# Transformer decoder layer with self-attention, cross-attention and a block-quantised gated feed-forward

A Trainium2 kernel in raw Bass, and a series of changes to it. Each change is traced through the code, then its result is given.

The kernel runs a first block for self-attention over 16 batches of 112 tokens, a short block that computes normalisation factors, and a last block for cross-attention and a gated feed-forward with block-scaled quantisation. In the last block each engine walks its own queue in rounds `n`, with the batches `new`, `now` and `old` at different stages. For each key chunk of 125 the tensor engine puts mask penalties and query-key products into the four banks of `scores`, the vector engine takes maxima and sums over heads, the scalar engine writes exponentials to `ex2`, and the Pool engine normalises them before the tensor engine multiplies them with `v`. Counting semaphores in `s` order the engines: most waits name a total computed from the batch, the chunk, the half or the tile pair, and `wide_uses` counts the uses of the shared `wide` banks. Finished rows go by DMA into `xt`, where pairs of 128-row tiles pass through the feed-forward and are stored.

## The inputs

The reference program's inputs, by name, type and shape:

~~~text
x: float32 [16, 112, 256]
ctx_1024: float32 [16, 375, 256]
mask_Bx1xSxS2_if1: int32 [16, 1, 112, 375]
L0_attn_Wq: float32 [256, 256]
L0_attn_bq: float32 [256]
L0_attn_Wk: float32 [256, 256]
L0_attn_bk: float32 [256]
L0_attn_Wv: float32 [256, 256]
L0_attn_bv: float32 [256]
L0_attn_Wo: float32 [256, 256]
L0_xattn_Wq: float32 [256, 256]
L0_xattn_bq: float32 [256]
L0_xattn_Wk: float32 [256, 256]
L0_xattn_bk: float32 [256]
L0_xattn_Wv: float32 [256, 256]
L0_xattn_bv: float32 [256]
L0_xattn_Wo: float32 [256, 256]
L0_xattn_bo: float32 [256]
L0_ffn_gate_w: float32 [1024, 256]
L0_ffn_up_w: float32 [1024, 256]
L0_ffn_down_w: float32 [256, 1024]
L0_ffn_s_in: float32 [1]
L0_ffn_s_in_down: float32 [1]
~~~

## The kernel

This version passes the check below. Parts that the changes do not touch are left out, as marked.

~~~python
from contextlib import ExitStack
import concourse.bass as bass
from concourse import mybir
FP32, BF16, I32 = mybir.dt.float32, mybir.dt.bfloat16, mybir.dt.int32
RMAX = bass.bass_isa.ReduceOp.max
ALU, ACT, AX = mybir.AluOpType, mybir.ActivationFunctionType, mybir.AxisListType
B, TOK, D = 16, 112, 256
H, DH = 16, 16
KEYS = 375
NKC, KP = 3, 125
FF = 1024
P = 128
NE = D // P
HM = H // NE
NPAIR = H // 2
BLK = 16
NT = B * TOK // P
NEG_SELF = -1.0e9
PEN = -(2.0 ** 100)
EPS = 1e-5
HALF = TOK // 2
SCALE = DH ** -0.5
# ... lines 23 to 27 left out
    def __init__(self):
        self.n = 0
    def value(self):
        return self.n
class Links(Count):
    def __init__(self, eng, sem):
        super().__init__()
        self.eng, self.sem = eng, sem
    def __call__(self, ins):
        self.n += 1
        ins.then_inc(self.sem, 1)
        self.eng.wait_ge(self.sem, self.value())
def wait(eng, sem, value):
    if isinstance(value, int) and value <= 0:
        return
    eng.wait_ge(sem, value)
def decoder_layer(nc, x, ctx_in, mask, a_wq, a_bq, a_wk, a_bk, a_wv, a_bv, a_wo,
                  c_wq, c_bq, c_wk, c_bk, c_wv, c_bv, c_wo, c_bo,
                  w_gate, w_up, w_down, s_in, s_in_down, out):
    with ExitStack() as stack:
        attention = ExitStack()
        def sb(name, shape, dt=FP32):
            return attention.enter_context(nc.sbuf_tensor(name, shape, dt))
        def keep(name, shape, dt=FP32):
            return stack.enter_context(nc.sbuf_tensor(name, shape, dt))
        def sem(name):
            return stack.enter_context(nc.semaphore(name))
# ... lines 55 to 62 left out
        all_stats = sb("all_stats", [TOK, B, 6])
        stats = all_stats[:, 0:2]
        rstd = sb("rstd", [TOK, B, 1])
        identf = sb("identf", [P, P])
        own2 = sb("own2", [P, 2])
        cq, ck, cv, cwo = (sb(n, [P, NE, D]) for n in ("cq", "ck", "cv", "cwo"))
        cbq, cbk = (sb(n, [P, NE]) for n in ("cbq", "cbk"))
        cbv, cbo = sb("cbv", [KP, D]), sb("cbo", [TOK, D])
        ctx_sb = sb("ctx_sb", [KP, 2, NKC, D])
        mask_sb = sb("mask_sb", [P, 2, 2, KEYS], I32)
        def two_heads(ap):
            return ap.rearrange("p (n s d) -> p n s d", s=2, d=DH)
        in_ctx, in_mask = [sem(f"in_ctx{r}") for r in range(2)], [sem(f"in_mask{r}") for r in range(2)]
        def load_context(sp, b, r):
            sp.dma_start(ctx_sb[:, r], ctx_in[b].rearrange("(p c) e -> p c e", c=NKC)).then_inc(in_ctx[r], 16)
        def load_mask(sp, b, r):
            halves = mask[b, 0].rearrange("(u t) k -> t u k", u=2)
            for n in range(2):
                sp.dma_start(mask_sb[64 * n:64 * n + HALF, r], halves).then_inc(in_mask[r], 16)
        one = ExitStack()
        def sa(name, shape, dt=FP32):
            return one.enter_context(nc.sbuf_tensor("a_" + name, shape, dt))
        def pa(name, shape, dt=FP32):
            return one.enter_context(nc.psum_tensor("a_" + name, shape, dt))
        raw = sa("raw", [P, 4, NE, D])
        wqT, wkT, wvT, woT = (sa(n, [P, NE, D]) for n in ("wqT", "wkT", "wvT", "woT"))
        raw_w = sa("raw_w", [P, 3, 2 * FF])
        abq, abk, abv = (sa(n, [P, NE]) for n in ("bq", "bk", "bv"))
# ... lines 91 to 100 left out
        WC = FF
        WBK = WC // BLK
# ... lines 103 to 118 left out
        XG = B // 4
        LAG, WFIRST, WN = 2, 6, 6
        def whole(ap):
            return ap.rearrange("(a p) e -> p a e", p=P)
        def weight_part(t, w, i):
            n, half = i // 2, i % 2
            return t[:, n, half * WC:(half + 1) * WC]
        def in_blocks(ap):
            return ap.rearrange("p (n s) -> p n s", s=BLK)
        def over_blocks(ap):
            return ap.unsqueeze(2).to_broadcast([P, WBK, BLK])
        with nc.Block() as block:
            @block.sync
            def _(sp):
                def load_x(g):
                    sp.dma_start(xs[:, g * XG:(g + 1) * XG, :], x[g * XG:(g + 1) * XG].rearrange("b t d -> t b d")
                                 ).then_inc(ld_x[g], 16)
                load_x(0)
                sp.dma_start(raw[:, 0], whole(a_wq)).then_inc(ld_w[0], 16)
                for g in range(1, 4):
                    load_x(g)
                sp.wait_ge(ld_b, 48)
                for n, w in enumerate((w_gate, w_up)):
                    sp.dma_start(raw_w[:, n].rearrange("p (n e) -> p n e", e=D),
                                 w.rearrange("(n p) e -> p n e", p=P)).then_inc(ld_f, 16)
                sp.dma_start(raw_w[:, 2].rearrange("p (n e) -> p n e", e=FF),
                             w_down.rearrange("(n p) e -> p n e", p=P)).then_inc(ld_f, 16)
                for dst, w in ((cq, c_wq), (ck, c_wk), (cv, c_wv), (cwo, c_wo)):
                    sp.dma_start(dst[:], whole(w)).then_inc(ld_c, 16)
                for dst, bias, rows in ((cbv, c_bv, KP), (cbo, c_bo, TOK)):
                    sp.dma_start(dst[:], bias.unsqueeze(0).to_broadcast([rows, D])).then_inc(ld_c, 16)
                with nc.allow_non_contiguous_dma(reason="biases, one value per partition"):
                    for dst, bias in ((cbq, c_bq), (cbk, c_bk)):
                        sp.dma_start(dst[:], bias.rearrange("(a p) -> p a", p=P)).then_inc(ld_c, 16)
                sp.wait_ge(s["zeroed"], 4)
                for b in range(2):
                    load_context(sp, b, b)
                    load_mask(sp, b, b)
                sp.wait_ge(ld_c, 16 * 8)
# ... lines 158 to 167 left out
                def chain(ins):
                    nonlocal made
                    made += 1
                    ins.then_inc(s["made"], 1)
                    pool.wait_ge(s["made"], made)
# ... lines 173 to 248 left out
                def shift(g):
                    dve.wait_ge(s["rstd"], g + 1)
                    part = mv[:, g * XG:(g + 1) * XG, 0]
                    dve.scalar_tensor_tensor(out=part, in0=part, scalar=-1.0, in1=rstd[:, g * XG:(g + 1) * XG, 0],
                                             op0=ALU.mult, op1=ALU.mult).then_inc(s["shift"], 1)
# ... lines 254 to 261 left out
                def row_max(b, u):
                    dve.wait_ge(s["s1_ps"], b + 1)
                    wait(dve, s["mT_ps"], b)
                    dve.tensor_reduce(mpad[:].rearrange("p g (j r) -> p j g r", r=32)[:, 2 * u:2 * u + 2, :, 2],
                                      s_ps[0:TOK, 2 * u:2 * u + 2, 0:4 * TOK].rearrange("p j (g k) -> p j g k", g=4),
                                      AX.X, ALU.max, negate=True).then_inc(s["max"], 1)
                def outputs(b):
                    dve.wait_ge(s["pv"], b + 1)
                    wait(dve, s["y_ps"], b)
                    link(dve.reciprocal(rden[:].rearrange("p c q -> p (c q)"), ho_ps[:, NE * TOK:2 * NE * TOK]))
                    dve.tensor_tensor(oT[:].rearrange("p c q -> p (c q)"), ho_ps[:, 0:NE * TOK],
                                      rden[:].rearrange("p c q -> p (c q)"), ALU.mult).then_inc(s["oT"], 1)
                def residual(b):
                    dve.wait_ge(s["y_ps"], b + 1)
                    dve.wait_ge(s["biased"], b + 1)
                    dve.tensor_tensor(xs[:, b, :], y_ps, xs[:, b, :], ALU.add).then_inc(s["y_read"], 1)
                    dve.wait_ge(s["y_read"], b + 1)
                    link(dve.bn_stats(stats[:, b % 2], xs[:, b, :]))
                    dve.bn_aggr(mv[:, b, :], stats[:, b % 2])
# ... lines 281 to 345 left out
                def normal(b):
                    act.wait_ge(s["shift"], b // XG + 1)
                    wait(act, s["xnT_ps"], b - 1)
                    act.activation(xn[:, b % 2], xs[:, b, :], ACT.Identity, bias=mv[:, b, 0:1],
                                   scale=rstd[:, b, 0:1]).then_inc(s["xn"], 1)
                def weight_copy(n, dst):
                    act.wait_ge(s["w_ps"], n + 1)
                    act.copy(dst[:].rearrange("p a b -> p (a b)"), s_ps[:, n]).then_inc(s["w_sb"], 1)
# ... lines 354 to 402 left out
            def _(pe):
                def weight_T(n):
                    pe.wait_ge(ld_w[n], 16)
                    for c in range(NE):
                        for a in range(NE):
                            o = (c * NE + a) * P
                            last = pe.transpose(s_ps[:, n, o:o + P], raw[:, n, a, c * P:(c + 1) * P], identf[:])
                    last.then_inc(s["w_ps"], 1)
# ... lines 411 to 456 left out
                def input_T(b):
                    pe.wait_ge(s["xn"], b + 1)
                    wait(pe, s["v"], b)
                    for c in range(NE):
                        last = pe.transpose(xv_ps[:, c * TOK:(c + 1) * TOK], xn[:, b % 2, c * P:(c + 1) * P],
                                            identf[0:TOK, 0:TOK])
                    last.then_inc(s["xnT_ps"], 1)
                def maxima_T(b):
                    pe.wait_ge(s["max"], 2 * b + 2)
                    wait(pe, s["y_read"], b - 1)
                    for g in range(4):
                        last = pe.transpose(mT_ps[:, g], mpad[:, g], identb[0:TOK, 0:TOK])
                    last.then_inc(s["mT_ps"], 1)
# ... lines 470 to 480 left out
                def project(b):
                    pe.wait_ge(s["oT"], b + 1)
                    wait(pe, s["mT"], min(b + 2, B))
                    for c in range(NE):
                        last = pe.matmul(y_ps, oT[:, c], woT[:, c, :], start=(c == 0), stop=(c == NE - 1))
                    last.then_inc(s["y_ps"], 1)
                def value(b):
                    for c in range(NE):
                        last = pe.matmul(v_ps, xnT[:, b % 2, c], wvT[:, c, :], start=(c == 0), stop=(c == NE - 1))
                    last.then_inc(s["v_ps"], 1)
                for t in range(B + LAG + 1):
                    b = t - LAG
# ... lines 493 to 523 left out
        def deviations(var_sem, pow_sem, shift_sem):
            with nc.Block() as block:
                @block.vector
                def _(dve):
                    dve.tensor_scalar(varp[:], mv[:, :, 1], EPS, None, ALU.add).then_inc(var_sem, 1)
                    dve.wait_ge(pow_sem, 1)
                    dve.scalar_tensor_tensor(out=mv[:, :, 0], in0=mv[:, :, 0], scalar=-1.0, in1=rstd[:, :, 0],
                                             op0=ALU.mult, op1=ALU.mult).then_inc(shift_sem, 1)
                @block.gpsimd
                def _(pool):
                    pool.wait_ge(var_sem, 1)
                    pool.tensor_tensor(rstd[:, :, 0], varp[:], minus_half[:], ALU.pow).then_inc(pow_sem, 1)
        deviations(sem("var2"), sem("rstd2"), sem("shift2"))
        NPT = NT // 2
        HC = 2 * FF
        HBK, XBK = HC // BLK, 2 * D // BLK
# ... lines 540 to 543 left out
        kT = sb("kT", [P, 2, NE, KEYS])
        v = sb("v", [P, 2, NKC, NPAIR, 3, DH])
        work = sb("work", [P, NKC * NPAIR * TOK * 2])
        ex2 = work[:].rearrange("p (k n t s) -> p k n t s", k=NKC, n=NPAIR, s=2)
        oT = sb("oT", [P, 2, NE, TOK])
        negmax = sb("negmax", [P, TOK], BF16)
        den = sb("den", [P, NKC, TOK])
        rden = sb("rden", [P, NKC, TOK])
        ctxT = sb("ctxT", [P, 2, NE, KEYS])
        pen = sb("pen", [P, 2, 2, NKC, KP], BF16)
        xt = sb("xt", [P, NT, D])
        x_stat, x_mv = sb("x_stat", [P, NT, 6]), sb("x_mv", [P, NT, 2])
        x_varp, x_rstd, x_shift_t, x_half = (sb(n, [P, NT]) for n in ("x_varp", "x_rstd", "x_sh", "x_half"))
        g6, rg = sb("g6", [P, 2]), sb("rg", [P, 2])
        g6_x = sb("g6_x", [P, XBK])
        rg_x = sb("rg_x", [P, XBK])
        x_unit, x_t = sb("x_unit", [P, 2 * D]), sb("x_t", [P, 2 * D])
        x_mag, x_r = sb("x_mag", [P, 2 * D], BF16), sb("x_r", [P, 2 * D], BF16)
        x_amax, x_sc, x_su, x_dq, x_inv = (sb("x_" + n, [P, XBK]) for n in ("amax", "sc", "su", "dq", "inv"))
        x_sm, x_sc8 = sb("x_sm", [P, XBK], BF16), sb("x_sc8", [P, XBK], BF16)
# ... lines 564 to 577 left out
        scores = attention.enter_context(nc.psum_tensor("scores", [P, 4, 512], FP32))
        head_out = attention.enter_context(nc.psum_tensor("head_out", [P, 512], FP32))
        small = attention.enter_context(nc.psum_tensor("small", [P, 512], FP32))
        wide = attention.enter_context(nc.psum_tensor("wide", [P, 2, 512], FP32))
# ... lines 582 to 586 left out
        def wT_ps(i):
            return scores[:, i % 4].bitcast(BF16)
        def weight_half(i):
            dst = (gateT, upT, downT)[i // 2][:].rearrange("p a b -> p (a b)")
            return dst[:, i % 2 * FF:(i % 2 + 1) * FF]
        def pair_output(h):
            c, j = h // 2 // 4, h // 2 % 4
            return head_out[32 * j:32 * j + 32, c * TOK:(c + 1) * TOK]
        def pair_values(rows, r, kc, h):
            return v[0:rows, r, kc, h // 2, h % 2:h % 2 + 2, :].rearrange("p s d -> p (s d)")
        def blocks(ap):
            return ap.rearrange("p (n s) -> p n s", s=BLK)
        def spread(ap, n):
            return ap.unsqueeze(2).to_broadcast([P, n, BLK])
# ... lines 601 to 608 left out
        def last_batch(p):
            return (2 * P * (p + 1) - 1) // TOK
        def pair_begun(n):
            return next((p for p in range(NPT - 1) if last_batch(p) + 2 == n), None)
        def in_turn(b):
            return (b, b % 2, b // 2) if 0 <= b < B else None
        WT = 6
        def values_read(b):
            return 3 * b + 3
        s = {n: sem("c_" + n) for n in (
            "xn", "biased", "pen", "xnT_ps", "small_read", "q_ps", "qz",
            "ctxT_ps", "wide_read", "k_ps", "v_ps", "s_ps", "max", "sm_ps", "exp", "rden", "prob",
            "pv", "oT", "y_ps", "x2", "wT_ps", "link_d", "link_p",
            "w_act", "w_dve", "consts", "x_var", "x_rstd", "x_shift", "x_norm", "x_amax", "x_dq", "x_inv", "x_t", "x_mag", "x_sum", "x_r", "x_q",
            "xT_ps", "xT", "gate_ps", "up_ps", "silu", "hidden", "inv", "t", "mag", "clipped", "qh",
            "hT_ps", "hT", "d_ps", "out")}
        x_in = [sem(f"x_in{p}") for p in range(NPT)]
        stored = [sem(f"stored{r}") for r in range(2)]
        with nc.Block() as block:
            @block.sync
            def _(sp):
                for n in range(B + 2):
                    if n + 1 >= 2 and n + 1 < B:
                        wait(sp, s["ctxT_ps"], n)
                        load_context(sp, n + 1, (n + 1) % 2)
                        wait(sp, s["pen"], n)
                        load_mask(sp, n + 1, (n + 1) % 2)
                    if n >= 2:
                        sp.wait_ge(s["x2"], n - 1)
                        for b, row, tile, off, rows in pieces():
                            if b == n - 2:
                                sp.dma_start(xt[off:off + rows, tile, :], xs[row:row + rows, b, :]
                                             ).then_inc(x_in[tile // 2], 16)
                rows = out.rearrange("b t d -> (b t) d").rearrange("(n p) d -> p n d", p=P)
                for p in range(NPT):
                    sp.wait_ge(s["out"], p + 1)
                    sp.dma_start(rows[:, 2 * p:2 * p + 2, :], ores[:, p % 2]).then_inc(stored[p % 2], 16)
                for r in range(2):
                    sp.wait_ge(stored[r], 16 * ((NPT + 1 - r) // 2))
            @block.vector
            def _(dve):
                link = Links(dve, s["link_d"])
                link(dve.memset(v[:, :, :, :, 1, :], 0.0))
                dve.memset(x_half[:], -0.5)
                dve.tensor_scalar(g6[:], gs[:], 1.0 / FP4_MAX, None, ALU.mult)
                link(dve.tensor_scalar(rg[:], gs[:], 1.0 + 2.0 ** -22, None, ALU.mult))
                link(dve.reciprocal(rg[:], rg[:]))
                dve.tensor_scalar(g6_x[:], g6[:, 0:1].to_broadcast([P, XBK]), 1.0, None, ALU.mult)
                dve.tensor_scalar(rg_x[:], rg[:, 0:1].to_broadcast([P, XBK]), 1.0, None, ALU.mult).then_inc(s["consts"], 1)
                def weight_piece(i):
                    dve.wait_ge(s["wT_ps"], i + 1)
                    dve.tensor_copy(weight_half(i), wT_ps(i)).then_inc(s["w_dve"], 1)
                def key_max(q, kc):
                    b, r, _ = q
                    wait(dve, s["s_ps"], 3 * b + kc + 1)
                    dve.tensor_reduce(negmax[0:KP, :],
                                      scores[0:KP, :, 0:4 * TOK].rearrange("p j (h t) -> p t j h", h=4),
                                      AX.XY, ALU.max, negate=True).then_inc(s["max"], 1)
                def head_sum(q, kc, u):
                    b, r, _ = q
                    half = slice(u * HALF, (u + 1) * HALF)
                    wait(dve, s["exp"], 6 * b + 2 * kc + 2)
                    link(dve.tensor_reduce(den[0:KP, kc, half], ex2[0:KP, kc, :, half, :].rearrange("p g t s -> p t g s"),
                                           AX.XY, ALU.add))
                def inverse(q, kc):
                    b, r, _ = q
                    dve.reciprocal(rden[0:KP, kc, :], den[0:KP, kc, :]).then_inc(s["rden"], 1)
                def values(q):
                    b, r, _ = q
                    wait(dve, s["v_ps"], b + 1)
                    wait(dve, s["pv"], 3 * b - 3)
                    for kc in range(NKC):
                        last = dve.tensor_tensor(v[0:KP, r, kc, :, 0:3:2, :],
                                                 two_heads(wide[0:KP, kc // 2, (kc % 2) * D:(kc % 2 + 1) * D]),
                                                 two_heads(cbv[:]), ALU.add)
                    last.then_inc(s["wide_read"], 1)
                def penalty(q):
                    b, r, half = q
                    wait(dve, in_mask[r], 32 * half + 32)
                    wait(dve, s["s_ps"], 3 * b - 3)
                    dve.tensor_scalar(pen[:, r], mask_sb[:, r].rearrange("t u (p c) -> t u c p", c=NKC), 0, PEN,
                                      ALU.is_equal, ALU.mult).then_inc(s["pen"], 1)
                def residual(q):
                    b, r, _ = q
                    wait(dve, s["y_ps"], b + 1)
                    wait(dve, s["biased"], b + 1)
                    dve.tensor_tensor(xs[:, b, :], small[0:TOK, 0:D], xs[:, b, :], ALU.add).then_inc(s["x2"], 1)
                def x_statistics(p):
                    dve.wait_ge(x_in[p], 16 * sum(tile // 2 == p for _, _, tile, _, _ in pieces()))
                    for t in (2 * p, 2 * p + 1):
                        last = dve.bn_stats(x_stat[:, t, :], xt[:, t, :])
                    link(last)
                def x_variance(p):
                    for t in (2 * p, 2 * p + 1):
                        last = dve.bn_aggr(x_mv[:, t, :], x_stat[:, t, :])
                    link(last)
                    dve.tensor_scalar(x_varp[:, 2 * p:2 * p + 2], x_mv[:, 2 * p:2 * p + 2, 1], EPS, None, ALU.add
                                      ).then_inc(s["x_var"], 1)
                def x_shift(p):
                    dve.wait_ge(s["x_rstd"], p + 1)
                    dve.scalar_tensor_tensor(out=x_shift_t[:, 2 * p:2 * p + 2], in0=x_mv[:, 2 * p:2 * p + 2, 0], scalar=-1.0,
                                             in1=x_rstd[:, 2 * p:2 * p + 2], op0=ALU.mult, op1=ALU.mult
                                             ).then_inc(s["x_shift"], 1)
                def x_block_max(p):
                    dve.wait_ge(s["x_norm"], 2 * p + 2)
                    dve.tensor_reduce(x_amax[:], blocks(x_unit[:]), AX.X, ALU.max,
                                      apply_absolute_value=True).then_inc(s["x_amax"], 1)
                def x_inverse(p):
                    dve.wait_ge(s["x_dq"], p + 1)
                    wait(dve, s["x_t"], p)
                    dve.reciprocal(x_inv[:], x_dq[:]).then_inc(s["x_inv"], 1)
                def x_shifted(p):
                    dve.wait_ge(s["x_mag"], p + 1)
                    dve.scalar_tensor_tensor(out=x_t[:], in0=x_mag[:], scalar=FP4_SHIFT, in1=x_t[:],
                                             op0=ALU.max, op1=ALU.add).then_inc(s["x_sum"], 1)
                def x_rounded(p):
                    dve.wait_ge(s["x_sum"], p + 1)
                    wait(dve, s["x_q"], p)
                    link(dve.scalar_tensor_tensor(out=x_r[:], in0=x_mag[:], scalar=FP4_SHIFT, in1=x_t[:],
                                                  op0=ALU.max, op1=ALU.subtract))
                    dve.tensor_scalar(x_r[:], x_r[:], FP4_MAX, -FP4_MAX, ALU.min, ALU.max).then_inc(s["x_r"], 1)
                def scales(p):
                    if p == 0:
# ... lines 732 to 762 left out
                def output(p):
                    dve.wait_ge(s["d_ps"], p + 1)
                    wait(dve, stored[p % 2], 16 * (p // 2))
                    dve.scalar_tensor_tensor(out=ores[:, p % 2], in0=y_ps, scalar=alpha[:, 2:3],
                                             in1=xt[:, 2 * p:2 * p + 2, :], op0=ALU.mult, op1=ALU.add
                                             ).then_inc(s["out"], 1)
                for n in range(-1, B):
# ... lines 770 to 774 left out
                        key_max(now, 0)
                    if old:
                        head_sum(old, 2, 1)
                        inverse(old, 2)
                    if older:
                        residual(older)
                    if second is not None:
                        x_shift(second)
                    if now:
                        values(now)
                        key_max(now, 1)
                        head_sum(now, 0, 0)
                        head_sum(now, 0, 1)
                        inverse(now, 0)
                    if first is not None:
                        x_statistics(first)
                    if second is not None:
                        x_block_max(second)
                    if third is not None:
                        x_shifted(third)
                    if now:
                        head_sum(now, 1, 0)
                        key_max(now, 2)
                        head_sum(now, 1, 1)
                        inverse(now, 1)
                    if new:
                        penalty(new)
                    if first is not None:
                        x_variance(first)
                    if second is not None:
                        x_inverse(second)
                    if third is not None:
                        x_rounded(third)
                    if n < 0:
                        for i in range(1, WT, 2):
                            weight_piece(i)
                final = in_turn(B - 1)
# ... lines 812 to 847 left out
            def _(act):
                def half_exp(q, kc, i):
                    b, r, _ = q
                    wait(act, s["sm_ps"], 6 * b + 2 * kc + i + 1)
                    wait(act, s["pv"], 3 * b + kc - 2)
                    act.activation(ex2[0:KP, kc, 4 * i:4 * i + 4].rearrange("p (j m) t s -> p j m s t", m=NE),
                                   scores[0:KP, 2 * i:2 * i + 2, 0:4 * TOK].rearrange("p j (m s t) -> p j m s t", m=NE, s=2),
                                   ACT.Exp).then_inc(s["exp"], 1)
                def normal(b):
                    wait(act, s["xnT_ps"], b - 1)
                    act.activation(xn[:, b % 2], xs[:, b, :], ACT.Identity, bias=mv[:, b, 0:1],
                                   scale=rstd[:, b, 0:1]).then_inc(s["xn"], 1)
                def input_copy(q):
                    b, r, _ = q
                    wait(act, s["xnT_ps"], b + 1)
                    wait(act, s["q_ps"], b - 1)
                    act.copy(xnT[:, r].rearrange("p a t -> p (a t)"), small[:, 0:NE * TOK]).then_inc(s["small_read"], 1)
                def context_copy(q):
                    b, r, _ = q
                    wait(act, s["ctxT_ps"], b + 1)
                    wait(act, s["v_ps"], b - 1)
                    act.copy(ctxT[:, r], wide[:, :, 0:KEYS]).then_inc(s["wide_read"], 1)
                def queries(q):
                    b, r, _ = q
                    wait(act, s["q_ps"], b + 1)
                    wait(act, s["qz"], b - 1)
                    for m in range(NE):
                        last = act.activation(qT[:, r, m], small[:, m * TOK:(m + 1) * TOK],
                                              ACT.Identity, bias=cbq[:, m:m + 1])
                    last.then_inc(s["small_read"], 1)
                def weight_piece(i):
                    act.wait_ge(s["wT_ps"], i + 1)
                    act.copy(weight_half(i), wT_ps(i)).then_inc(s["w_act"], 1)
                def output_copy(q):
                    b, r, _ = q
                    wait(act, s["pv"], 3 * b + 3)
                    wait(act, s["y_ps"], b - 1)
                    act.copy(oT[:, r].rearrange("p g t -> p (g t)"), head_out[:, 0:NE * TOK]).then_inc(s["oT"], 1)
                def keys(q, m):
                    b, r, _ = q
                    wait(act, s["k_ps"], 2 * b + m + 1)
                    wait(act, s["s_ps"], 3 * b - 3)
                    last = act.activation(kT[:, r, m], wide[:, m, 0:KEYS], ACT.Identity, bias=cbk[:, m:m + 1])
                    if m == NE - 1:
                        last.then_inc(s["wide_read"], 1)
                def x_normal(p):
                    act.wait_ge(s["x_shift"], p + 1)
                    wait(act, s["x_t"], p)
                    for a in range(2):
                        t = 2 * p + a
                        act.activation(x_unit[:, a * D:(a + 1) * D], xt[:, t, :], ACT.Identity,
                                       bias=x_shift_t[:, t:t + 1], scale=x_rstd[:, t:t + 1]).then_inc(s["x_norm"], 1)
                def x_magnitude(p):
                    act.wait_ge(s["x_t"], p + 1)
                    wait(act, s["x_r"], p)
                    act.activation(x_mag[:], x_t[:], ACT.Abs, scale=FP4_SHIFT).then_inc(s["x_mag"], 1)
                def input_T_copy(p):
                    act.wait_ge(s["xT_ps"], p + 1)
                    wait(act, s["up_ps"], 2 * p)
                    act.copy(xT[:], xT_ps).then_inc(s["xT"], 1)
                def gated(p, a):
                    n = 2 * p + a
                    act.wait_ge(s["gate_ps"], n + 1)
                    wait(act, s["hidden"], n - 1)
                    act.activation(silu[:, a].rearrange("p (c f) -> p c f", c=2), gate_ps, ACT.Silu,
                                   scale=alpha[:, 0:1]).then_inc(s["silu"], 1)
                def magnitude(p, a):
                    c = slice(a * FF, (a + 1) * FF)
                    act.wait_ge(s["t"], 2 * p + a + 1)
                    act.activation(mag[:, c], unit_t[:, c], ACT.Abs, scale=FP4_SHIFT).then_inc(s["mag"], 1)
                def hidden_T_copy(p, a):
                    act.wait_ge(s["hT_ps"], 2 * p + a + 1)
                    wait(act, s["d_ps"], p)
                    act.copy(hT[:, a], hT_ps).then_inc(s["hT"], 1)
                normal(0)
                for n in range(-1, B):
                    new, now, old = in_turn(n + 1), in_turn(n), in_turn(n - 1)
                    second, third = pair_begun(n - 1), pair_begun(n - 2)
                    if now:
                        half_exp(now, 0, 0)
                        half_exp(now, 0, 1)
                    if new:
                        input_copy(new)
                        context_copy(new)
                    if third is not None:
                        x_magnitude(third)
                    if second is not None:
                        x_normal(second)
                    if now:
                        half_exp(now, 1, 0)
                        half_exp(now, 1, 1)
# ... lines 939 to 980 left out
            def _(pool):
                link = Links(pool, s["link_p"])
                def normalise(q, kc):
                    b, r, _ = q
                    wait(pool, s["rden"], 3 * b + kc + 1)
                    over = rden[0:KP, kc, :].unsqueeze(1).unsqueeze(3).to_broadcast([KP, NPAIR, TOK, 2])
                    pool.tensor_tensor(ex2[0:KP, kc], ex2[0:KP, kc], over, ALU.mult).then_inc(s["prob"], 1)
                def own_queries(q):
                    b, r, _ = q
                    wait(pool, s["s_ps"], 3 * b - 3)
                    wait(pool, s["small_read"], 2 * b + 2)
                    pool.tensor_tensor(qz[:, r], qT[:, r].unsqueeze(2).to_broadcast([P, NE, 2, TOK]),
                                       own2[:].unsqueeze(1).unsqueeze(3).to_broadcast([P, NE, 2, TOK]),
                                       ALU.mult).then_inc(s["qz"], 1)
                def output_bias(q):
                    b, r, _ = q
                    pool.wait_ge(s["xn"], b + 1)
                    pool.tensor_tensor(xs[:, b, :], xs[:, b, :], cbo[:], ALU.add).then_inc(s["biased"], 1)
                def x_deviation(p):
                    pool.wait_ge(s["x_var"], p + 1)
                    c = slice(2 * p, 2 * p + 2)
                    pool.tensor_tensor(x_rstd[:, c], x_varp[:, c], x_half[:, c], ALU.pow).then_inc(s["x_rstd"], 1)
# ... lines 1003 to 1013 left out
                def x_units(p):
                    pool.wait_ge(s["x_inv"], p + 1)
                    wait(pool, s["x_r"], p)
                    pool.tensor_tensor(blocks(x_t[:]), blocks(x_unit[:]), spread(x_inv[:], XBK), ALU.mult).then_inc(s["x_t"], 1)
                def x_product(p):
                    pool.wait_ge(s["x_r"], p + 1)
                    pool.tensor_tensor(blocks(qx[:, 2 * p:2 * p + 2, :].rearrange("p a d -> p (a d)")), blocks(x_r[:]),
                                       spread(x_sc8[:], XBK), ALU.mult).then_inc(s["x_q"], 1)
                def units(p):
                    pool.wait_ge(s["inv"], p + 1)
                    wait(pool, s["clipped"], p)
                    if p == 0:
                        pool.wait_ge(s["pv"], 3 * B)
                    for a in range(2):
                        c, bs = slice(a * FF, (a + 1) * FF), slice(a * HBK // 2, (a + 1) * HBK // 2)
                        pool.tensor_tensor(blocks(unit_t[:, c]), blocks(unit[:, p % 2, c]), spread(inv[:, bs], HBK // 2),
                                           ALU.mult).then_inc(s["t"], 1)
                def product(p):
                    pool.wait_ge(s["clipped"], p + 1)
                    wait(pool, s["hT_ps"], 2 * p - 2)
                    for a in range(2):
                        c, bs = slice(a * FF, (a + 1) * FF), slice(a * HBK // 2, (a + 1) * HBK // 2)
                        pool.tensor_tensor(blocks(qv[:, p % 2, c]), blocks(r16[:, c]), spread(sc8[:, p % 2, bs], HBK // 2),
                                           ALU.mult).then_inc(s["qh"], 1)
                pool.wait_ge(s["consts"], 1)
                for n in range(-1, B):
                    new, now, old = in_turn(n + 1), in_turn(n), in_turn(n - 1)
# ... lines 1041 to 1077 left out
            def _(pe):
                acts, projects, wide_uses = Count(), Count(), Count()
                def small_free():
                    wait(pe, s["small_read"], acts.value())
                    wait(pe, s["x2"], projects.value())
                def wide_free():
                    wait(pe, s["wide_read"], wide_uses.value())
                    wide_uses.n += 1
                def score(q, kc):
                    b, r, _ = q
                    for i in range(2):
                        wait(pe, s["exp"], 6 * b + 2 * kc - 1 + i)
                        for u in range(2):
                            for n in range(2):
                                bank = scores[0:KP, 2 * i + n, 0:4 * TOK].rearrange("p (a t) -> p a t", t=TOK)
                                pe.matmul(bank[:, :, u * HALF:(u + 1) * HALF], pen[64 * n:64 * n + HALF, r, u, kc, :],
                                          identb[64 * n:64 * n + HALF, 64 * n:64 * n + HALF].unsqueeze(1).to_broadcast([HALF, 4, HALF]),
                                          start=(u == 0), stop=False, skip_group_check=True)
                    for m in range(NE):
                        for j in range(4):
                            rows = slice(32 * j, 32 * j + 32)
                            last = pe.matmul(scores[0:KP, j % 2 * 2 + j // 2, m * 2 * TOK:(m + 1) * 2 * TOK],
                                             kT[rows, r, m, kc * KP:(kc + 1) * KP],
                                             qz[rows, r, m].rearrange("p s t -> p (s t)"),
                                             start=False, stop=False, skip_group_check=True)
                    last.then_inc(s["s_ps"], 1)
                def less_max(q, kc):
                    b, r, _ = q
                    wait(pe, s["max"], 3 * b + kc + 1)
                    for j in range(4):
                        last = pe.matmul(scores[0:KP, j, 0:4 * TOK], identb[0:KP, 0:KP],
# ... lines 1109 to 1112 left out
                def head_outputs(q, kc, chunk):
                    b, r, _ = q
                    if chunk == 0:
                        wait(pe, s["prob"], 3 * b + kc + 1)
                        wait(pe, s["wide_read"], values_read(b))
                        if kc == 0:
                            wait(pe, s["oT"], b)
                    for n in range(2):
                        for j in range(4):
                            h = chunk * HM + 2 * j + n
                            last = pe.matmul(pair_output(h), pair_values(KP, r, kc, h), ex2[0:KP, kc, j % 2 * 4 + j // 2 * 2 + chunk, :, n],
                                             start=(kc == 0 and chunk == 0 and n == 0),
                                             stop=(kc == NKC - 1 and n == 1), skip_group_check=True)
                    if chunk == NE - 1:
                        last.then_inc(s["pv"], 1)
                def input_T(q):
                    b, r, _ = q
                    wait(pe, s["xn"], b + 1)
                    small_free()
                    acts.n += 1
# ... lines 1133 to 1144 left out
                def weight_T(i):
                    if i >= 4:
                        pe.wait_ge(s["w_dve"] if i % 2 else s["w_act"], (i - 4) // 2 + 1)
                    n, half = i // 2, i % 2
                    for j in range(FF // P):
# ... lines 1150 to 1165 left out
                def key(q, m):
                    if m == 0:
                        wide_free()
                    for c in range(NE):
                        last = pe.matmul(wide[:, m, 0:KEYS], ck[:, c, m * P:(m + 1) * P],
                                         ctxT[:, q[1], c, :], start=(c == 0), stop=(c == NE - 1))
                    last.then_inc(s["k_ps"], 1)
                def value(q, kc):
                    if kc == 0:
                        wide_free()
                    for c in range(NE):
                        last = pe.matmul(wide[0:KP, kc // 2, (kc % 2) * D:(kc % 2 + 1) * D],
                                         ctxT[:, q[1], c, kc * KP:(kc + 1) * KP], cv[:, c, :],
                                         start=(c == 0), stop=(c == NE - 1))
                    if kc == NKC - 1:
                        last.then_inc(s["v_ps"], 1)
                def project(q):
                    b, r, _ = q
                    wait(pe, s["oT"], b + 1)
                    small_free()
                    projects.n += 1
                    for c in range(NE):
                        last = pe.matmul(small[0:TOK, 0:D], oT[:, r, c, :], cwo[:, c, :],
                                         start=(c == 0), stop=(c == NE - 1))
                    last.then_inc(s["y_ps"], 1)
                def x_T(p):
                    pe.wait_ge(s["x_q"], p + 1)
                    wait(pe, s["xT"], p)
                    if p == 0:
                        wait(pe, s["wide_read"], wide_uses.value())
                    for a in range(2):
                        for c in range(NE):
                            last = pe.transpose(xT_ps[:, a, c, :], qx[:, 2 * p + a, c * P:(c + 1) * P], identb[:])
                    last.then_inc(s["xT_ps"], 1)
                def gate(p, a):
# ... lines 1201 to 1203 left out
                    if n == 0:
                        pe.wait_ge(s["exp"], 6 * B - 1)
                    wait(pe, s["silu"], n)
                    for h in range(2):
# ... lines 1208 to 1211 left out
                def up(p, a):
                    n = 2 * p + a
                    if n == 0:
                        pe.wait_ge(s["exp"], 6 * B)
                    wait(pe, s["hidden"], n)
                    for h in range(2):
# ... lines 1218 to 1239 left out
                for n in range(-1, B):
                    new, now, old = in_turn(n + 1), in_turn(n), in_turn(n - 1)
                    if now:
                        wait(pe, s["qz"], n + 1)
                        wait(pe, s["pen"], n + 1)
                        wait(pe, s["wide_read"], wide_uses.value())
                        if n == 0:
                            pe.wait_ge(s["w_act"], WT // 2)
                            pe.wait_ge(s["w_dve"], WT // 2)
                        score(now, 0)
                        value(now, 0)
                        value(now, 1)
                        less_max(now, 0)
                        value(now, 2)
                    if old:
                        head_outputs(old, 1, 0)
                        head_outputs(old, 1, 1)
                    if now:
                        score(now, 1)
# ... lines 1259 to 1317 left out
_INS = ["x", "ctx_1024", "mask_Bx1xSxS2_if1"] + ["L0_attn_" + n for n in ("Wq", "bq", "Wk", "bk", "Wv", "bv", "Wo")] + [
    "L0_xattn_" + n for n in ("Wq", "bq", "Wk", "bk", "Wv", "bv", "Wo", "bo")] + [
    "L0_ffn_" + n for n in ("gate_w", "up_w", "down_w", "s_in", "s_in_down")]
def kernel(**inputs):
# ... lines 1322 to 1327 left out
    for name in _INS:
        a = _np.ascontiguousarray(inputs[name])
        arrays[f"in_{name}"] = a
        args.append(nc.dram_tensor(f"in_{name}", a.shape, _mybir.dt.from_np(a.dtype), kind="ExternalInput").ap())
    args.append(nc.dram_tensor("out_x", (B, TOK, D), FP32, kind="ExternalOutput").ap())
# ... lines 1333 to 1336 left out
~~~

## The check

Each version is built for the chip and then run in the instruction-level simulator with its race detector on. The run must end, and the outputs must be finite and agree with the reference within bounds. A version can fail by a data race (a PSUM bank conflict among them), a semaphore race, a deadlock, NaN or inf, wrong values, a read of memory that it has not written, or a refusal by the build. The simulator fills memory that was never written with NaN and refuses most reads of bytes that still belong to an earlier tile.

## Change 1, to the kernel above

This one passes the check and is taken as given; a later change starts from it.

~~~diff
--- before.py
+++ after.py
@@ -619,7 +619,7 @@
             "xn", "biased", "pen", "xnT_ps", "small_read", "q_ps", "qz",
             "ctxT_ps", "wide_read", "k_ps", "v_ps", "s_ps", "max", "sm_ps", "exp", "rden", "prob",
             "pv", "oT", "y_ps", "x2", "wT_ps", "link_d", "link_p",
-            "w_act", "w_dve", "consts", "x_var", "x_rstd", "x_shift", "x_norm", "x_amax", "x_dq", "x_inv", "x_t", "x_mag", "x_sum", "x_r", "x_q",
+            "bv_parts", "w_act", "w_dve", "consts", "x_var", "x_rstd", "x_shift", "x_norm", "x_amax", "x_dq", "x_inv", "x_t", "x_mag", "x_sum", "x_r", "x_q",
             "xT_ps", "xT", "gate_ps", "up_ps", "silu", "hidden", "inv", "t", "mag", "clipped", "qh",
             "hT_ps", "hT", "d_ps", "out")}
         x_in = [sem(f"x_in{p}") for p in range(NPT)]
~~~

## Change 2, on top of change 1

~~~diff
--- before.py
+++ after.py
@@ -551,6 +551,8 @@
         rden = sb("rden", [P, NKC, TOK])
         ctxT = sb("ctxT", [P, 2, NE, KEYS])
         pen = sb("pen", [P, 2, 2, NKC, KP], BF16)
+        ones, bv_parts = sb("ones", [P, KP], BF16), sb("bv_parts", [P, D], BF16)
+        bv_rest, bv_part = sb("bv_rest", [KP, D]), sb("bv_part", [KP, D], BF16)
         xt = sb("xt", [P, NT, D])
         x_stat, x_mv = sb("x_stat", [P, NT, 6]), sb("x_mv", [P, NT, 2])
         x_varp, x_rstd, x_shift_t, x_half = (sb(n, [P, NT]) for n in ("x_varp", "x_rstd", "x_sh", "x_half"))
@@ -648,7 +650,18 @@
             @block.vector
             def _(dve):
                 link = Links(dve, s["link_d"])
+                dve.memset(ones[:], 1.0)
+                dve.memset(bv_parts[:], 0.0)
                 link(dve.memset(v[:, :, :, :, 1, :], 0.0))
+                def value_bias():
+                    rest = cbv
+                    for n in range(3):
+                        link(dve.tensor_copy(bv_part[:], rest[:]))
+                        last = dve.tensor_copy(bv_parts[32 * n:32 * n + 1, :], bv_part[32 * n:32 * n + 1, :])
+                        if n < 2:
+                            link(dve.tensor_tensor(bv_rest[:], rest[:], bv_part[:], ALU.subtract))
+                            rest = bv_rest
+                    last.then_inc(s["bv_parts"], 1)
                 dve.memset(x_half[:], -0.5)
                 dve.tensor_scalar(g6[:], gs[:], 1.0 / FP4_MAX, None, ALU.mult)
                 link(dve.tensor_scalar(rg[:], gs[:], 1.0 + 2.0 ** -22, None, ALU.mult))
@@ -673,15 +686,6 @@
                 def inverse(q, kc):
                     b, r, _ = q
                     dve.reciprocal(rden[0:KP, kc, :], den[0:KP, kc, :]).then_inc(s["rden"], 1)
-                def values(q):
-                    b, r, _ = q
-                    wait(dve, s["v_ps"], b + 1)
-                    wait(dve, s["pv"], 3 * b - 3)
-                    for kc in range(NKC):
-                        last = dve.tensor_tensor(v[0:KP, r, kc, :, 0:3:2, :],
-                                                 two_heads(wide[0:KP, kc // 2, (kc % 2) * D:(kc % 2 + 1) * D]),
-                                                 two_heads(cbv[:]), ALU.add)
-                    last.then_inc(s["wide_read"], 1)
                 def penalty(q):
                     b, r, half = q
                     wait(dve, in_mask[r], 32 * half + 32)
@@ -781,7 +785,6 @@
                     if second is not None:
                         x_shift(second)
                     if now:
-                        values(now)
                         key_max(now, 1)
                         head_sum(now, 0, 0)
                         head_sum(now, 0, 1)
@@ -799,6 +802,8 @@
                         inverse(now, 1)
                     if new:
                         penalty(new)
+                    if n < 0:
+                        value_bias()
                     if first is not None:
                         x_variance(first)
                     if second is not None:
@@ -867,6 +872,13 @@
                     wait(act, s["ctxT_ps"], b + 1)
                     wait(act, s["v_ps"], b - 1)
                     act.copy(ctxT[:, r], wide[:, :, 0:KEYS]).then_inc(s["wide_read"], 1)
+                def values(q):
+                    b, r, _ = q
+                    wait(act, s["v_ps"], b + 1)
+                    wait(act, s["pv"], 3 * b - 3)
+                    act.copy(v[0:KP, r, :, :, 0:3:2, :].rearrange("p k n s d -> p (k n) s d"),
+                             wide[0:KP].rearrange("p a b -> p (a b)")[:, 0:NKC * D].rearrange("p (n s d) -> p n s d", s=2, d=DH)
+                             ).then_inc(s["wide_read"], 1)
                 def queries(q):
                     b, r, _ = q
                     wait(act, s["q_ps"], b + 1)
@@ -926,6 +938,7 @@
                     if now:
                         half_exp(now, 0, 0)
                         half_exp(now, 0, 1)
+                        values(now)
                     if new:
                         input_copy(new)
                         context_copy(new)
@@ -1173,10 +1186,11 @@
                 def value(q, kc):
                     if kc == 0:
                         wide_free()
+                    out = wide[0:KP, kc // 2, (kc % 2) * D:(kc % 2 + 1) * D]
+                    pe.matmul(out, ones[0:65, :], bv_parts[0:65, :], start=True, stop=False)
                     for c in range(NE):
-                        last = pe.matmul(wide[0:KP, kc // 2, (kc % 2) * D:(kc % 2 + 1) * D],
-                                         ctxT[:, q[1], c, kc * KP:(kc + 1) * KP], cv[:, c, :],
-                                         start=(c == 0), stop=(c == NE - 1))
+                        last = pe.matmul(out, ctxT[:, q[1], c, kc * KP:(kc + 1) * KP], cv[:, c, :],
+                                         start=False, stop=(c == NE - 1))
                     if kc == NKC - 1:
                         last.then_inc(s["v_ps"], 1)
                 def project(q):
@@ -1246,6 +1260,7 @@
                         if n == 0:
                             pe.wait_ge(s["w_act"], WT // 2)
                             pe.wait_ge(s["w_dve"], WT // 2)
+                            pe.wait_ge(s["bv_parts"], 1)
                         score(now, 0)
                         value(now, 0)
                         value(now, 1)
~~~

The change adds the value bias in value by a matmul of ones with bv_parts, three BF16 parts of cbv, and moves values to the scalar engine as a copy. Two things are to be checked: whether the wait on s["bv_parts"] covers all rows of ones and bv_parts that value reads, and whether values, in its new queue position, keeps every s["wide_read"] count satisfiable and matched to its use.

The memsets fill all of `ones` and `bv_parts` ahead of `link(dve.memset(v[:, :, :, :, 1, :], 0.0))`, on a strict FIFO queue. `value_bias` then writes rows 0, 32 and 64, and `s["bv_parts"]` rises on the row 64 copy, after linked instructions that follow the other two. The wait for 1 thus covers rows 0 to 64: three parts of `cbv`, otherwise zeros. In round -1 `value_bias` has no wait on round 0. The matmul of `ones` starts each group, and the two ctxT matmuls add to it.

Each batch increments `s["wide_read"]` three times, in `context_copy`, `keys` and `values`, so `values_read(b)` is still `3 * b + 3`. `values(now)` stands before `context_copy(new)` on the scalar queue, so the context transpose's turn in `wide` is freed without that copy.

Its own waits are met. `half_exp(now, 0, 0)`, earlier on the queue, already waited on `s["pv"]` for `3 * b - 2`, above `3 * b - 3`. `s["v_ps"]` comes from `value(now, 2)`, which has no wait and follows `less_max(now, 0)`. The copy takes columns 0 to 767 of `wide`, chunk by chunk, into slots 0 and 2.

Verdict: it passes the check.

Result: the version passed the check.

## Change 3, to the kernel above

~~~diff
--- before.py
+++ after.py
@@ -1096,7 +1096,7 @@
                     for m in range(NE):
                         for j in range(4):
                             rows = slice(32 * j, 32 * j + 32)
-                            last = pe.matmul(scores[0:KP, j % 2 * 2 + j // 2, m * 2 * TOK:(m + 1) * 2 * TOK],
+                            last = pe.matmul(scores[0:KP, j, m * 2 * TOK:(m + 1) * 2 * TOK],
                                              kT[rows, r, m, kc * KP:(kc + 1) * KP],
                                              qz[rows, r, m].rearrange("p s t -> p (s t)"),
                                              start=False, stop=False, skip_group_check=True)
@@ -1120,7 +1120,7 @@
                     for n in range(2):
                         for j in range(4):
                             h = chunk * HM + 2 * j + n
-                            last = pe.matmul(pair_output(h), pair_values(KP, r, kc, h), ex2[0:KP, kc, j % 2 * 4 + j // 2 * 2 + chunk, :, n],
+                            last = pe.matmul(pair_output(h), pair_values(KP, r, kc, h), ex2[0:KP, kc, 2 * j + chunk, :, n],
                                              start=(kc == 0 and chunk == 0 and n == 0),
                                              stop=(kc == NKC - 1 and n == 1), skip_group_check=True)
                     if chunk == NE - 1:
~~~

The change makes score write row group j into bank j of scores and makes head_outputs read slot 2 * j + chunk of ex2. Two things are to be checked: whether score, half_exp and head_outputs agree on which head each ex2 slot holds, and whether each bank of scores is released through s["exp"] and holds its pen terms before a kT matmul accumulates there.

`score` writes row group j, heads 8m + 2j and 8m + 2j + 1, into bank j, with `m` choosing columns `m * 2 * TOK` onward. `half_exp` turns bank k into slots 2k and 2k + 1 of `ex2`, one for each `m`, with the head's parity as last index. Row group j is thus in slot 2j + m. `head_outputs` reads slot `2 * j + chunk` at parity n for `h = chunk * HM + 2 * j + n`, the same head for every j.

`half_exp` for chunk kc and half i brings `s["exp"]` to `6 * b + 2 * kc + i + 1`, so the wait for `6 * b + 2 * kc - 1 + i` means that the preceding chunk's half i has read banks 2i and 2i + 1. Both waits and all eight pen matmuls stand before the first kT matmul.

A bank's two pen matmuls share one n, hence one row tile, and only u = 0 has start. Each bank then takes kT products from one row group only. The collision measured on the Trainium skill's PSUM page is between row tiles of one tiling mode; pen's 56 rows and kT's 32 use different modes.

Verdict: it passes the check.

Result: the version passed the check.

## Change 4, on top of change 3

~~~diff
--- before.py
+++ after.py
@@ -69,16 +69,15 @@
         cbq, cbk = (sb(n, [P, NE]) for n in ("cbq", "cbk"))
         cbv, cbo = sb("cbv", [KP, D]), sb("cbo", [TOK, D])
         ctx_sb = sb("ctx_sb", [KP, 2, NKC, D])
-        mask_sb = sb("mask_sb", [P, 2, 2, KEYS], I32)
+        mask_sb = sb("mask_sb", [P, 2, KEYS], I32)
         def two_heads(ap):
             return ap.rearrange("p (n s d) -> p n s d", s=2, d=DH)
         in_ctx, in_mask = [sem(f"in_ctx{r}") for r in range(2)], [sem(f"in_mask{r}") for r in range(2)]
         def load_context(sp, b, r):
             sp.dma_start(ctx_sb[:, r], ctx_in[b].rearrange("(p c) e -> p c e", c=NKC)).then_inc(in_ctx[r], 16)
         def load_mask(sp, b, r):
-            halves = mask[b, 0].rearrange("(u t) k -> t u k", u=2)
             for n in range(2):
-                sp.dma_start(mask_sb[64 * n:64 * n + HALF, r], halves).then_inc(in_mask[r], 16)
+                sp.dma_start(mask_sb[64 * n:64 * n + HALF, r], mask[b, 0, n * HALF:(n + 1) * HALF]).then_inc(in_mask[r], 16)
         one = ExitStack()
         def sa(name, shape, dt=FP32):
             return one.enter_context(nc.sbuf_tensor("a_" + name, shape, dt))
@@ -550,7 +549,7 @@
         den = sb("den", [P, NKC, TOK])
         rden = sb("rden", [P, NKC, TOK])
         ctxT = sb("ctxT", [P, 2, NE, KEYS])
-        pen = sb("pen", [P, 2, 2, NKC, KP], BF16)
+        pen = sb("pen", [P, 2, NKC, KP], BF16)
         xt = sb("xt", [P, NT, D])
         x_stat, x_mv = sb("x_stat", [P, NT, 6]), sb("x_mv", [P, NT, 2])
         x_varp, x_rstd, x_shift_t, x_half = (sb(n, [P, NT]) for n in ("x_varp", "x_rstd", "x_sh", "x_half"))
@@ -686,7 +685,7 @@
                     b, r, half = q
                     wait(dve, in_mask[r], 32 * half + 32)
                     wait(dve, s["s_ps"], 3 * b - 3)
-                    dve.tensor_scalar(pen[:, r], mask_sb[:, r].rearrange("t u (p c) -> t u c p", c=NKC), 0, PEN,
+                    dve.tensor_scalar(pen[:, r], mask_sb[:, r].rearrange("t (p c) -> t c p", c=NKC), 0, PEN,
                                       ALU.is_equal, ALU.mult).then_inc(s["pen"], 1)
                 def residual(q):
                     b, r, _ = q
@@ -1085,14 +1084,14 @@
                     wide_uses.n += 1
                 def score(q, kc):
                     b, r, _ = q
-                    for i in range(2):
-                        wait(pe, s["exp"], 6 * b + 2 * kc - 1 + i)
-                        for u in range(2):
-                            for n in range(2):
-                                bank = scores[0:KP, 2 * i + n, 0:4 * TOK].rearrange("p (a t) -> p a t", t=TOK)
-                                pe.matmul(bank[:, :, u * HALF:(u + 1) * HALF], pen[64 * n:64 * n + HALF, r, u, kc, :],
-                                          identb[64 * n:64 * n + HALF, 64 * n:64 * n + HALF].unsqueeze(1).to_broadcast([HALF, 4, HALF]),
-                                          start=(u == 0), stop=False, skip_group_check=True)
+                    wait(pe, s["exp"], 6 * b + 2 * kc - 1)
+                    for i, (n, j) in enumerate(((0, 0), (1, 1), (0, 2), (1, 3), (0, 1), (1, 0), (0, 3), (1, 2))):
+                        if i == 2:
+                            wait(pe, s["exp"], 6 * b + 2 * kc)
+                        pe.matmul(scores[0:KP, j, 0:4 * TOK].rearrange("p (a t) -> p a t", t=TOK)[:, :, n * HALF:(n + 1) * HALF],
+                                  pen[64 * n:64 * n + HALF, r, kc, :],
+                                  identb[64 * n:64 * n + HALF, 64 * n:64 * n + HALF].unsqueeze(1).to_broadcast([HALF, 4, HALF]),
+                                  start=(i < 4), stop=False, skip_group_check=True)
                     for m in range(NE):
                         for j in range(4):
                             rows = slice(32 * j, 32 * j + 32)
~~~

The change loads one half of the mask's query rows per partition group, drops the u axis from mask_sb and pen, and reorders the penalty matmuls in score. Two things are to be checked: whether each bank of scores receives both query halves in their own columns, with start only on its first matmul, and whether the two s["exp"] waits precede the first write to the banks each releases.

`load_mask` puts query rows `n * HALF` to `(n + 1) * HALF` on partitions 64n onward, and the penalty matmul writes columns `n * HALF:(n + 1) * HALF` of each of the four head blocks. Every j appears once with each n, and `start=(i < 4)` marks the first matmul of each of the four banks, so columns and flags are right.

The first wait on `s["exp"]` stands before i = 0 and i = 1, which write banks 0 and 1; the second stands before i = 2 and i = 3, the first writes to banks 2 and 3. Those releases hold.

What fails is the row tile. At i = 1, (1, 1) writes bank 1 with a stationary operand on partitions 64 to 119. At i = 4, (0, 1) writes bank 1 from partitions 0 to 55. The only wait between them is for `6 * b + 2 * kc`, a scalar-engine count that says nothing of i = 1. The PSUM page of the Trainium skill says that such row tiles in one bank and quadrant collide on the chip. Bank 1 is met first; banks 0, 3 and 2 repeat it.

Verdict: it fails with a data race.

Result: the version failed with a data race.

~~~text
PsumBankConflict: PSUM bank conflict (core 0): PE WRITE(scores) and the earlier PE WRITE(scores) both use PSUM bank 1, partitions 0-31, and nothing orders them: the earlier instruction is PE instruction #1268 and engine PE is only synchronized with PE instructions through #1266. PSUM collision: two Tensor Engine matmuls from different row tiles (stationary operands at SBUF partitions 64 and 0, tiling mode 64x128) write the same PSUM bank quadrant (partitions 0-124 and 0-124) without ordering. The PE array runs different row tiles of one tiling mode concurrently; on trn2 this is NRT error 1004 (PSUM_COLLISION) at 4 or more fp32 columns per matmul and silently wrong sums at 1-2 columns. Order the two with a semaphore wait, or put them on different banks. (neuron-cc's scheduler fences such pairs, in a pass concourse does not run; Tile serializes the accesses to each PSUM bank.)
[cut]
~~~
